# A change to a kernel

A Trainium2 kernel in Tile for eight cores. Each change is traced through the code before it is run; then its result is given, and at the end why.

## The inputs

From the reference program:

~~~python
kernel_name = 'mk_prb_d1_jaxref_r8_a74348'
~~~

The reference program's inputs, by name, type and shape, before any split over the cores:

~~~text
L0_attn_x: bfloat16 [8, 512, 128]
L0_attn_Wqkv: bfloat16 [384, 128]
L0_attn_bqkv: bfloat16 [384]
L0_attn_Wo: bfloat16 [128, 128]
L0_attn_bo: bfloat16 [128]
L0_ffn_Wqkv: bfloat16 [6, 128, 3072]
L0_ffn_q_scale: bfloat16 [6, 64]
L0_ffn_k_scale: bfloat16 [6, 64]
L0_ffn_Wo: bfloat16 [6, 1024, 128]
L0_ffn_ln_g: bfloat16 [6, 128]
L0_ffn_ln_b: bfloat16 [6, 128]
L0_ffn_W1: bfloat16 [6, 128, 682]
L0_ffn_b1: bfloat16 [6, 682]
L0_ffn_W2: bfloat16 [6, 341, 128]
L0_ffn_b2: bfloat16 [6, 128]
~~~

## The kernel

This version passes the check below. Lines that stand in the diff are not repeated here, as marked.

~~~python
import math
import numpy as np
import concourse.bass as bass
import concourse.tile as tile
from concourse import mybir
BF = mybir.dt.bfloat16
F32 = mybir.dt.float32
A = mybir.AluOpType
AF = mybir.ActivationFunctionType
NPBF = mybir.dt.np(BF)
DEPTH, NH, DH, S, D, NI = 6, 16, 64, 512, 128, 341
MB = [(0, 128), (128, 128), (256, 85)]
HT = 256
def input_shard_spec():
    return {"L0_attn_x": (("core_a", "core_b", "hbm"), None, None)}
def _tables():
    half = np.arange(0, DH, 2, dtype=np.float64)
    inv_freq = 1.0 / 10000.0 ** (half / DH)
    t = np.arange(S, dtype=np.float64)
    fr = t[:, None] * inv_freq[None, :]
    base = (half + 0.4 * DH) / (1.4 * DH)
    sc = base[None, :] ** ((t[:, None] - S // 2) / 16.0)
    cos, sin = np.cos(fr).T, np.sin(fr).T
    sc = sc.T
    C = np.concatenate([cos, cos], 0)
    Sg = np.concatenate([-sin, sin], 0)
    s2 = np.concatenate([sc, sc], 0)
    tab = np.stack([C * s2, Sg * s2, C / s2, Sg / s2], 0)
    tab = np.concatenate([tab, tab], 1)
    return tab.astype(NPBF)
def _masks():
    p = np.arange(128) % 64
    i = np.arange(32)
    ok = (p[:, None] >= i[None, :]) & (p[:, None] <= i[None, :] + 32)
    m = np.where(ok, 0.0, -1e30).astype(np.float32)
    full = np.broadcast_to(m[:, None, None, :], (128, 8, 2, 32)).copy()
    first = full.copy()
    first[0:32, :, 0, :] = -1e30
    return np.stack([full, first], 0).reshape(2, 128, 512).astype(NPBF)
def kernel(tc, ins, outs):
    nc = tc.nc
    out = outs[0]
    PS = bass.MemoryType.PSUM
    tabD = nc.inline_tensor(_tables(), name="rot_tables")
    maskD = nc.inline_tensor(_masks(), name="band_masks")
    identD = nc.inline_tensor(np.eye(128).astype(NPBF), name="ident_bf")
    identFD = nc.inline_tensor(np.eye(128).astype(np.float32), name="ident_f32")
    cenD = nc.inline_tensor((np.eye(128) - 1.0 / 128).astype(NPBF), name="center")
    e4 = np.zeros((128, 4, 32), np.float32)
    for pi in range(4):
        for hh in range(2):
            e4[64 * hh:64 * hh + 64, pi, 4 * hh + pi] = 1.0
    e4D = nc.inline_tensor(e4.astype(NPBF), name="onehot_pair")
    oh = np.zeros((128, 16, 32), np.float32)
    for h in range(16):
        oh[0:64, h, 16 * (h % 2) + h // 2] = 1.0
        oh[64:128, h, 16 * (h % 2) + 8 + h // 2] = 1.0
    ohD = nc.inline_tensor(oh.astype(NPBF), name="onehot_head")
    import contextlib
    st = contextlib.ExitStack()
# ... lines 61 to 71 stand in the diff
        nc.sync.dma_start(x_tok[:], ins["L0_attn_x"][0].rearrange("(c p) d -> p c d", p=128))
        ident = cst.tile([128, 128], BF, name="ident")
        nc.sync.dma_start(ident[:], identD[:, :])
        identF = cst.tile([128, 128], F32, name="identF")
        nc.sync.dma_start(identF[:], identFD[:, :])
        wqkv, wo, w1, w2 = [], [], [], []
        Wq, Wod, W1d, W2d = ins["L0_ffn_Wqkv"], ins["L0_ffn_Wo"], ins["L0_ffn_W1"], ins["L0_ffn_W2"]
        def load_layer(l):
            t = wp.tile([128, 3072], BF, name="wqkv_", tag="wqkv")
            nc.sync.dma_start(t[:], Wq[l])
            wqkv.append(t)
            t = wp.tile([128, 8, 128], BF, name="wo_", tag="wo")
            nc.sync.dma_start(t[:], Wod[l].rearrange("(p r) d -> r p d", r=128))
            wo.append(t)
            t = wp.tile([128, 682], BF, name="w1_", tag="w1")
            nc.sync.dma_start(t[:], W1d[l])
            w1.append(t)
            t = wp.tile([128, 3, 128], BF, name="w2_", tag="w2")
            nc.sync.dma_start(t[:, 0:2, :], W2d[l][0:256].rearrange("(m r) d -> r m d", r=128))
            nc.sync.dma_start(t[0:85, 2, :], W2d[l][256:341])
            w2.append(t)
        load_layer(0)
        tabs = cst.tile([128, 4, S], BF, name="tabs")
        nc.sync.dma_start(tabs[:], tabD[:, :, :].rearrange("k p t -> p k t"))
        vp = cst.tile([6, 13, 128], BF, name="vp")
        nc.vector.memset(vp[:], 0.0)
        qs, ks = ins["L0_ffn_q_scale"], ins["L0_ffn_k_scale"]
        for i, src in ((0, qs), (2, ks)):
            for hh in range(2):
                nc.scalar.dma_start(vp[:, i, 64 * hh:64 * hh + 64], src[:, :])
                nc.scalar.dma_start(vp[:, i + 1, 64 * hh:64 * hh + 32], src[:, 32:64])
                nc.scalar.dma_start(vp[:, i + 1, 64 * hh + 32:64 * hh + 64], src[:, 0:32])
        nc.scalar.dma_start(vp[:, 4, :], ins["L0_ffn_ln_g"][:, :])
        nc.scalar.dma_start(vp[:, 5, :], ins["L0_ffn_ln_b"][:, :])
        nc.scalar.dma_start(vp[:, 6, :], ins["L0_ffn_b2"][:, :])
        b1 = ins["L0_ffn_b1"]
        for m, (o, n) in enumerate(MB):
            nc.scalar.dma_start(vp[:, 7 + m, 0:n], b1[:, o:o + n])
            nc.scalar.dma_start(vp[:, 10 + m, 0:n], b1[:, NI + o:NI + o + n])
        masks = cst.tile([128, 2, 512], BF, name="masks")
        nc.sync.dma_start(masks[:], maskD[:, :, :].rearrange("k p t -> p k t"))
        e4t = cst.tile([128, 4, 32], BF, name="e4t")
        nc.sync.dma_start(e4t[:], e4D[:, :, :])
        oht = cst.tile([128, 16, 32], BF, name="oht")
        nc.sync.dma_start(oht[:], ohD[:, :, :])
        cen = cst.tile([128, 128], BF, name="cen")
        nc.sync.dma_start(cen[:], cenD[:, :])
        o128 = cst.tile([128, 128], BF, name="o128")
        nc.vector.memset(o128[:], 1.0 / 128)
        eps = cst.tile([128, 1], F32, name="eps")
        nc.vector.memset(eps[:], 1e-5)
        nb32 = cst.tile([128, 1], F32, name="nb32")
        nc.vector.memset(nb32[:], -32.0 * math.log(2.0))
        nb64 = cst.tile([128, 1], F32, name="nb64")
        nc.vector.memset(nb64[:], -64.0 * math.log(2.0))
        wm = cst.tile([128, 3, 128], BF, name="wm")
        nc.scalar.dma_start(wm[:], ins["L0_attn_Wqkv"][:, :].rearrange("(k p) d -> p k d", p=128))
        wom = cst.tile([128, 16, 32], BF, name="wom")
        nc.gpsimd.memset(wom[:], 0.0)
        nc.scalar.dma_start(wom[:, :, 0:8], ins["L0_attn_Wo"][:, :].rearrange("o (r e) -> o r e", e=8))
        bqk = cst.tile([128, 2, 16], BF, name="bqk")
        nc.gpsimd.memset(bqk[:], 0.0)
        bm = ins["L0_attn_bqkv"][:].rearrange("(r c) -> c r", c=24)
        for g in range(4):
            for i in range(2):
                with nc.allow_non_contiguous_dma(reason="small bias"):
                    nc.scalar.dma_start(bqk[32 * g:32 * g + 8, i, :], bm[8 * i:8 * i + 8, :])
        bv = cst.tile([128, 4, 8], BF, name="bv")
        bvs = ins["L0_attn_bqkv"][:].rearrange("(b g c) -> g b c", g=4, c=24)
        for g in range(4):
            nc.scalar.dma_start(bv[32 * g:32 * g + 32, :, :], bvs[g:g + 1, :, 16:24].to_broadcast([32, 4, 8]))
        bo = cst.tile([128, 1], BF, name="bo")
        nc.scalar.dma_start(bo[:], ins["L0_attn_bo"][:].unsqueeze(1))
        X = [cst.tile([128, S], F32, name=f"X{i}") for i in range(2)]
        xs = [cst.tile([128, S], BF, name=f"xs{i}") for i in range(2)]
# ... lines 147 to 153 stand in the diff
        for c in range(4):
            nc.vector.bn_stats(stt[:, c, :], xf[:, c, :])
            nc.vector.bn_aggr(mv[:, c, :], stt[:, c, :])
# ... lines 157 to 166 stand in the diff
            nc.vector.tensor_copy(xst[0:64, lo:hi], Xt[0:64, lo:hi])
            a = max(lo, 1)
            nc.vector.tensor_copy(xst[64:128, a:hi], Xt[64:128, a - 1:hi - 1])
# ... lines 170 to 176 stand in the diff
        nc.vector.tensor_copy(vec[:], pv_[:, :, 0:6])
        lnb = cst.tile([128, 6], BF, name="lnb")
        nc.vector.tensor_copy(lnb[:], vec[:, 5, :])
        rt, w1g, b1p = [], [], []
        def prep_layer(l):
            if l > 0:
                load_layer(l)
            t = wp.tile([128, 4, S], BF, name="rt_", tag="rt")
            for k in range(4):
                nc.vector.tensor_scalar(t[:, k, :], tabs[:, k, :], vec[:, k, l:l + 1], None, A.mult)
            rt.append(t)
# ... lines 188 to 194 stand in the diff
            t = wp.tile([128, 6], F32, name="b1p_", tag="b1p")
# ... lines 196 to 356 stand in the diff
            nc.gpsimd.memset(wqp[:], 0.0)
            for i in range(2):
                nc.vector.tensor_copy(wqp[:, i, :, 0:8], wT[:, :, 8 * i:8 * i + 8])
            xv = xnT[:].rearrange("p (a g t) -> p g a t", g=4, t=32)
# ... lines 361 to 367 stand in the diff
                                             start=True, stop=True, tile_position=(0, 32 * g), skip_group_check=True)
                    nc.vector.tensor_tensor(qk[i][:, :, 4 * r8:4 * r8 + 4, :].rearrange("p a r t -> p r a t"),
                                            ps[:].rearrange("p r (a t) -> p r a t", t=32),
# ... lines 371 to 377 stand in the diff
                                     rhs=wT[:, rho:16:4, 16:24], start=True, stop=True, tile_position=(0, 32 * rho), skip_group_check=True)
            nc.vector.tensor_tensor(vm[:, :, :, 0:8], ps[:], bv[:].unsqueeze(1).to_broadcast([128, 16, 4, 8]), A.add)
            ones32 = cst.tile([128, 32], BF, name="ones32")
# ... lines 381 to 387 stand in the diff
                                         start=True, stop=True, tile_position=(0, 32 * g), skip_group_check=True)
                nc.vector.tensor_copy(woT[:, 4 * r4:4 * r4 + 4, :], pt[:])
# ... lines 390 to 439 stand in the diff
            cc.wait_inc(recv, 16, acquire=[every[:]])
        nc.sync.dma_start(out.rearrange("b (c p) d -> p b c d", p=128), every[:].rearrange("p b (c d) -> p b c d", c=4))
~~~

## The check

Each version is built for the chip and then run in the instruction-level simulator with its race detector on. The run must end, and the outputs must be finite and agree with the reference within bounds. A version can fail by a data race, a semaphore race, a deadlock, NaN or inf, wrong values, a read of memory that it has not written, or a refusal by the build. The simulator fills memory that was never written with NaN and refuses most reads of bytes that still belong to an earlier tile. Tile gives a tile its slot at its first write; tiles of one tag take their slots in the order in which the code first writes them, while other ready work may be reordered; a deadlock over slots is found when the kernel is built.

## Change 1, to the kernel above

~~~diff
--- before.py
+++ after.py
@@ -61,11 +61,19 @@
     with st:
         cst = st.enter_context(tc.tile_pool(name="cst", bufs=1))
         wp = st.enter_context(tc.tile_pool(name="wp", bufs=2))
+        kp = st.enter_context(tc.tile_pool(name="kp", bufs=2))
         sb = st.enter_context(tc.tile_pool(name="sb", bufs=2))
         sm = st.enter_context(tc.tile_pool(name="sm", bufs=2))
-        big = st.enter_context(tc.tile_pool(name="big", bufs=2, space=PS))
-        p1 = st.enter_context(tc.tile_pool(name="p1", bufs=2, space=PS))
-        pm = st.enter_context(tc.tile_pool(name="pm", bufs=1, space=PS))
+        gen = st.enter_context(tc.tile_pool(name="gen", bufs=3, space=PS))
+        pss = st.enter_context(tc.tile_pool(name="pss", bufs=2, space=PS))
+        ppo = st.enter_context(tc.tile_pool(name="ppo", bufs=2, space=PS))
+        pnd = st.enter_context(tc.tile_pool(name="pnd", bufs=1, space=PS))
+        def act(*a, **k):
+            return nc.scalar.activation(*a, **k)
+        def swap_dma(dst, src):
+            for blk in range(4):
+                o = blk ^ 1
+                nc.sync.dma_start(dst[32 * blk:32 * blk + 32], src[32 * o:32 * o + 32])
         drp = st.enter_context(tc.tile_pool(name="drp", bufs=4, space=bass.MemoryType.DRAM))
         nc.scalar.preload_act_table_set("natural_log_exp_and_others")
         x_tok = cst.tile([128, 4, 128], BF, name="x_tok")
@@ -147,7 +155,7 @@
         xnT = cst.tile([128, S], BF, name="xnT")
         for t in xs:
             nc.vector.memset(t[64:128, 0:1], 0.0)
-        xf = cst.tile([128, 4, 128], F32, name="xf")
+        xf = sb.tile([128, 4, 128], F32, name="xf", tag="rd")
         nc.vector.tensor_copy(xf[:], x_tok[:])
         stt = sm.tile([128, 4, 6], F32, name="stt")
         mv = cst.tile([128, 4, 2], F32, name="mv")
@@ -157,10 +165,10 @@
         rs = cst.tile([128, 4], F32, name="rs")
         nc.scalar.activation(rs[:], mv[:, :, 1], AF.Ln, bias=eps[:])
         nc.scalar.activation(rs[:], rs[:], AF.Exp, scale=-0.5)
-        xn = cst.tile([128, 4, 128], F32, name="xn")
+        xn = sb.tile([128, 4, 128], F32, name="xn", tag="rd")
         for c in range(4):
             nc.vector.tensor_scalar(xn[:, c, :], xf[:, c, :], mv[:, c, 0:1], rs[:, c:c + 1], A.subtract, A.mult)
-            pt = p1.tile([128, 512], F32, name="pt", tag="p1")
+            pt = gen.tile([128, 512], F32, name="pt", tag="gen")
             nc.tensor.transpose(pt[:, 0:128], xn[:, c, :], identF[:])
             nc.vector.tensor_copy(X[0][:, 128 * c:128 * c + 128], pt[:, 0:128])
         def shift_copy(Xt, xst, lo, hi):
@@ -170,7 +178,7 @@
         shift_copy(X[0], xs[0], 0, 256)
         shift_copy(X[0], xs[0], 256, 512)
         nc.vector.tensor_copy(xnT[:], X[0][:])
-        pv_ = p1.tile([128, 13, 8], BF, name="pv_", tag="p1")
+        pv_ = gen.tile([128, 13, 8], BF, name="pv_", tag="gen")
         for i in range(13):
             nc.tensor.transpose(pv_[:, i, 0:6], vp[:, i, :], ident[0:6, 0:6])
         vec = cst.tile([128, 13, 6], F32, name="vec")
@@ -188,7 +196,7 @@
             t = wp.tile([128, 682], BF, name="w1g_", tag="w1g")
             nc.vector.tensor_scalar(t[:], w1[l][:], vec[:, 4, l:l + 1], None, A.mult)
             w1g.append(t)
-            pb = p1.tile([128, 6], F32, name="pb", tag="p1")
+            pb = gen.tile([128, 6], F32, name="pb", tag="gen")
             for m, (o, n) in enumerate(MB):
                 nc.tensor.matmul(pb[0:n, m:m + 1], lhsT=w1[l][:, o:o + n], rhs=lnb[:, l:l + 1], start=True, stop=True)
                 nc.tensor.matmul(pb[0:n, 3 + m:4 + m], lhsT=w1[l][:, NI + o:NI + o + n], rhs=lnb[:, l:l + 1], start=True, stop=True)
@@ -196,161 +204,190 @@
             for m, (o, n) in enumerate(MB):
                 nc.vector.tensor_tensor(t[0:n, m:6:3], pb[0:n, m:6:3], vec[0:n, 7 + m:13:3, l], A.add)
             b1p.append(t)
-        K = [cst.tile([128, 8, 32 + S], BF, name=f"K{i}") for i in range(2)]
+        K = [kp.tile([128, 8, 32 + S], BF, name="K", tag="K") for i in range(2)]
         for t in K:
             nc.gpsimd.memset(t[:, :, 0:32], 0.0)
-        vnat_prev = [None]
-        def half_layer(l, hf):
+        vnat_prev = {}
+        def half_stream(hf):
             lo = HT * hf
-            W = wqkv[l]
-            xsl = xs[0]
-            Kt = K[l % 2]
-            raws, sws, rots = [], [], []
-            n2 = p1.tile([128, HT], F32, name="n2", tag="p1")
-            for kind in range(2):
-                for grp in range(2):
-                    gi = 2 * kind + grp
-                    ps = big.tile([128, 4, HT], F32, name="psqk", tag="big")
-                    for pi in range(4):
-                        col = 1024 * kind + 128 * (4 * grp + pi)
-                        nc.tensor.matmul(ps[:, pi, :], lhsT=W[:, col:col + 128], rhs=xsl[:, lo:lo + HT], start=True, stop=True)
-                    raw = sb.tile([128, 4, HT], BF, name="raw", tag="raw", bufs=5)
-                    nc.scalar.activation(raw[:], ps[:], AF.Copy)
-                    sw = sb.tile([128, 4, HT], BF, name="sw", tag="sw", bufs=3)
-                    for blk in range(4):
-                        src = blk ^ 1
-                        nc.sync.dma_start(sw[32 * blk:32 * blk + 32], raw[32 * src:32 * src + 32])
-                    sq = sb.tile([128, 4, HT], BF, name="sq", tag="sq", bufs=2)
-                    nc.vector.tensor_tensor(sq[:], raw[:], raw[:], A.mult)
-                    for pi in range(4):
-                        nc.tensor.matmul(n2[32 * gi:32 * gi + 32, :], lhsT=e4t[:, pi, :], rhs=sq[:, pi, :],
-                                         start=(pi == 0), stop=(pi == 3), tile_position=(0, 32 * gi), skip_group_check=True)
-                    raws.append(raw)
-                    sws.append(sw)
-            n2s = sm.tile([128, HT], F32, name="n2s")
-            nc.vector.tensor_scalar(n2s[:], n2[:], 1e-24, None, A.max)
-            lg = sm.tile([128, HT], F32, name="lg")
-            nc.scalar.activation(lg[:], n2s[:], AF.Ln)
-            rc = sm.tile([128, HT], BF, name="rc")
-            nc.scalar.activation(rc[:], lg[:], AF.Exp, scale=-0.5)
-            dr = drp.tile([128, HT], BF, name="dr")
-            nc.sync.dma_start(dr[:, :], rc[:])
-            qrot = []
-            for gi in range(4):
-                kind, grp = gi // 2, gi % 2
-                rb = sb.tile([128, 4, HT], BF, name="rb", tag="rb", bufs=3)
-                for hh in range(2):
-                    src = dr[32 * gi + 4 * hh:32 * gi + 4 * hh + 4, :].rearrange("(o a) t -> o (a t)", o=1)
-                    nc.sync.dma_start(rb[64 * hh:64 * hh + 64].rearrange("p a t -> p (a t)"), src.to_broadcast([64, 4 * HT]))
-                tc_ = rt[l][:, 2 * kind, lo:lo + HT].unsqueeze(1).to_broadcast([128, 4, HT])
-                ts_ = rt[l][:, 2 * kind + 1, lo:lo + HT].unsqueeze(1).to_broadcast([128, 4, HT])
-                m1 = sb.tile([128, 4, HT], BF, name="m1", tag="m1", bufs=3)
-                nc.vector.tensor_tensor(m1[:], raws[gi][:], tc_, A.mult)
-                m2 = sb.tile([128, 4, HT], BF, name="m2", tag="m2", bufs=2)
-                nc.vector.tensor_tensor(m2[:], sws[gi][:], ts_, A.mult)
-                nc.vector.tensor_tensor(m1[:], m1[:], m2[:], A.add)
-                if kind == 0:
-                    o = sb.tile([128, 4, HT], BF, name="qrot", tag="qrot", bufs=4)
-                    nc.vector.tensor_tensor(o[:], m1[:], rb[:], A.mult)
-                    qrot.append(o)
-                else:
-                    nc.vector.tensor_tensor(Kt[:, 4 * grp:4 * grp + 4, 32 + lo:32 + lo + HT], m1[:], rb[:], A.mult)
-            att = sb.tile([128, 8, HT], BF, name="att", tag="att", bufs=2)
-            for cc in range(HT // 128):
-                c = lo // 128 + cc
-                pv = big.tile([128, 1024], F32, name="psv", tag="big")
-                for j in range(2):
-                    nc.tensor.matmul(pv[:, 512 * j:512 * j + 512], lhsT=xsl[:, 128 * c:128 * c + 128],
-                                     rhs=W[:, 2048 + 512 * j:2560 + 512 * j], start=True, stop=True)
-                vn = sb.tile([128, 1024], BF, name="vn", tag="vn", bufs=3)
-                nc.scalar.activation(vn[:], pv[:], AF.Copy)
-                vs = sb.tile([128, 1024], BF, name="vs", tag="vs", bufs=2)
-                nc.sync.dma_start(vs[32:128, :], vn[0:96, :])
-                if c == 0:
-                    nc.gpsimd.memset(vs[0:32, :], 0.0)
-                else:
-                    nc.sync.dma_start(vs[0:32, :], vnat_prev[0][96:128, :])
-                vnat_prev[0] = vn
-                ss = big.tile([128, 2, 8, 2, 32], F32, name="pss", tag="big")
-                for hh in range(2):
-                    nc.tensor.matmul(ss[:, hh].rearrange("p a b t -> p (a b t)"), lhsT=ident[:],
-                                     rhs=masks[:, 1 if c == 0 else 0, :], start=True, stop=False, skip_group_check=True)
+            for l in range(DEPTH):
+                W = wqkv[l]
+                xsl = xs[0]
+                Kt = K[l % 2]
+                raws, sws = [], []
+                n2 = gen.tile([128, HT], F32, name="n2", tag="gen")
+                for kind in range(2):
+                    raw8 = sb.tile([128, 8, HT], BF, name="raw", tag="raw", bufs=2)
+                    sw8 = sb.tile([128, 8, HT], BF, name="sw", tag="sw", bufs=2)
+                    for grp in range(2):
+                        gi = 2 * kind + grp
+                        raw = raw8[:, 4 * grp:4 * grp + 4]
+                        for j in range(2):
+                            ps = gen.tile([128, 2, HT], F32, name="psqk", tag="gen")
+                            for i in range(2):
+                                col = 1024 * kind + 128 * (4 * grp + 2 * j + i)
+                                nc.tensor.matmul(ps[:, i, :], lhsT=W[:, col:col + 128], rhs=xsl[:, lo:lo + HT], start=True, stop=True)
+                            act(raw[:, 2 * j:2 * j + 2, :], ps[:], AF.Copy)
+                        sq = sb.tile([128, 4, HT], BF, name="sq", tag="sq", bufs=2)
+                        nc.vector.tensor_tensor(sq[:], raw, raw, A.mult)
+                        for pi in range(4):
+                            nc.tensor.matmul(n2[32 * gi:32 * gi + 32, :], lhsT=e4t[:, pi, :], rhs=sq[:, pi, :],
+                                             start=(pi == 0), stop=(pi == 3), tile_position=(0, 32 * gi), skip_group_check=True)
+                        raws.append(raw)
+                        sws.append(sw8[:, 4 * grp:4 * grp + 4])
+                    swap_dma(sw8, raw8)
+                    yield
+                n2s = sm.tile([128, HT], F32, name="n2s")
+                nc.vector.tensor_scalar(n2s[:], n2[:], 1e-24, None, A.max)
+                lg = sm.tile([128, HT], F32, name="lg")
+                act(lg[:], n2s[:], AF.Ln)
+                rc = sm.tile([128, HT], BF, name="rc")
+                act(rc[:], lg[:], AF.Exp, scale=-0.5)
+                dr = drp.tile([128, HT], BF, name="dr")
+                nc.sync.dma_start(dr[:, :], rc[:])
+                rbs = []
+                for gi in range(4):
+                    rb = sb.tile([128, 4, HT], BF, name="rb", tag="rb", bufs=4)
+                    for hh in range(2):
+                        src = dr[32 * gi + 4 * hh:32 * gi + 4 * hh + 4, :].rearrange("(o a) t -> o (a t)", o=1)
+                        nc.sync.dma_start(rb[64 * hh:64 * hh + 64].rearrange("p a t -> p (a t)"), src.to_broadcast([64, 4 * HT]))
+                    rbs.append(rb)
+                vns, vss = [], []
+                for cc in range(HT // 128):
+                    c = lo // 128 + cc
+                    vn = sb.tile([128, 1024], BF, name="vn", tag="vn", bufs=4)
+                    for j in range(2):
+                        pv = gen.tile([128, 512], F32, name="psv", tag="gen")
+                        nc.tensor.matmul(pv[:], lhsT=xsl[:, 128 * c:128 * c + 128],
+                                         rhs=W[:, 2048 + 512 * j:2560 + 512 * j], start=True, stop=True)
+                        act(vn[:, 512 * j:512 * j + 512], pv[:], AF.Copy)
+                    vs = sb.tile([128, 1024], BF, name="vs", tag="vs", bufs=3)
+                    nc.sync.dma_start(vs[32:128, :], vn[0:96, :])
+                    if c == 0:
+                        nc.gpsimd.memset(vs[0:32, :], 0.0)
+                    else:
+                        nc.sync.dma_start(vs[0:32, :], vnat_prev[(l, c - 1)][96:128, :])
+                    vnat_prev[(l, c)] = vn
+                    vns.append(vn)
+                    vss.append(vs)
+                yield
+                m1s = []
+                for gi in range(4):
+                    kind = gi // 2
+                    tc_ = rt[l][:, 2 * kind, lo:lo + HT].unsqueeze(1).to_broadcast([128, 4, HT])
+                    ts_ = rt[l][:, 2 * kind + 1, lo:lo + HT].unsqueeze(1).to_broadcast([128, 4, HT])
+                    m1 = sb.tile([128, 4, HT], BF, name="m1", tag="m1", bufs=4)
+                    nc.vector.tensor_tensor(m1[:], raws[gi], tc_, A.mult)
+                    m2 = sb.tile([128, 4, HT], BF, name="m2", tag="m2", bufs=2)
+                    nc.vector.tensor_tensor(m2[:], sws[gi], ts_, A.mult)
+                    nc.vector.tensor_tensor(m1[:], m1[:], m2[:], A.add)
+                    m1s.append(m1)
+                    if gi == 1:
+                        yield
+                qrot = []
+                for gi in range(4):
+                    kind, grp = gi // 2, gi % 2
+                    if kind == 0:
+                        o = sb.tile([128, 4, HT], BF, name="qrot", tag="qrot", bufs=4)
+                        nc.vector.tensor_tensor(o[:], m1s[gi][:], rbs[gi][:], A.mult)
+                        qrot.append(o)
+                    else:
+                        nc.vector.tensor_tensor(Kt[:, 4 * grp:4 * grp + 4, 32 + lo:32 + lo + HT], m1s[gi][:], rbs[gi][:], A.mult)
+                yield
+                att = sb.tile([128, 8, HT], BF, name="att", tag="att", bufs=2)
+                pTs, rds = [], []
+                for cc in range(HT // 128):
+                    c = lo // 128 + cc
+                    pT = sb.tile([128, 2, 8, 2, 32], BF, name="pT", tag="pT", bufs=3)
+                    dn = gen.tile([32, 64], F32, name="dn", tag="gen")
+                    sss = []
+                    for hh in range(2):
+                        ss = pss.tile([128, 8, 2, 32], F32, name="ss", tag="ss")
+                        nc.tensor.matmul(ss[:].rearrange("p a b t -> p (a b t)"), lhsT=ident[:],
+                                         rhs=masks[:, 1 if c == 0 else 0, :], start=True, stop=False, skip_group_check=True)
+                        sss.append(ss)
+                    for pair in range(8):
+                        for par in range(2):
+                            for rg in range(2):
+                                for hh in range(2):
+                                    k0 = 128 * c + 32 * par + 64 * rg
+                                    q0 = 128 * cc + 64 * rg + 32 * par
+                                    nc.tensor.matmul(sss[hh][64 * rg:64 * rg + 64, pair, par, :],
+                                                     lhsT=Kt[64 * hh:64 * hh + 64, pair, k0:k0 + 64],
+                                                     rhs=qrot[pair // 4][64 * hh:64 * hh + 64, pair % 4, q0:q0 + 32],
+                                                     start=False, stop=True, tile_position=(64 * hh, 64 * rg), skip_group_check=True)
+                    for hh in range(2):
+                        act(pT[:, hh], sss[hh][:], AF.Exp, scale=8.0)
+                        for pair in range(8):
+                            nc.tensor.matmul(dn[:], lhsT=oht[:, 2 * pair + hh, :], rhs=pT[:, hh, pair].rearrange("p b t -> p (b t)"),
+                                             start=(hh == 0 and pair == 0), stop=(hh == 1 and pair == 7))
+                    dl = sm.tile([32, 64], F32, name="dl")
+                    act(dl[:], dn[:], AF.Ln, scale=2.0 ** -32)
+                    dx = sm.tile([32, 64], F32, name="dx")
+                    act(dx[:], dl[:], AF.Exp, scale=-1.0, bias=nb32[0:32])
+                    dd = drp.tile([32, 64], F32, name="dd")
+                    nc.sync.dma_start(dd[:, :], dx[:])
+                    rd = sb.tile([128, 2, 8, 64], F32, name="rd", tag="rd", bufs=2)
+                    for hh in range(2):
+                        src = dd[16 * hh:16 * hh + 16, :].rearrange("(o a) t -> o (a t)", o=1)
+                        nc.sync.dma_start(rd[64 * hh:64 * hh + 64].rearrange("p r a t -> p (r a t)"), src.to_broadcast([64, 1024]))
+                    pTs.append(pT)
+                    rds.append(rd)
+                    yield
+                for cc in range(HT // 128):
+                    pos = [ppo.tile([128, 8, 64], F32, name="po", tag="po") for _ in range(2)]
+                    for pair in range(8):
+                        for par in range(2):
+                            vt = vns[cc] if par else vss[cc]
+                            for rg in range(2):
+                                for hh in range(2):
+                                    nc.tensor.matmul(pos[rg][64 * hh:64 * hh + 64, pair, 32 * par:32 * par + 32],
+                                                     lhsT=vt[64 * rg:64 * rg + 64, 128 * pair + 64 * hh:128 * pair + 64 * hh + 64],
+                                                     rhs=pTs[cc][64 * rg:64 * rg + 64, hh, pair, par, :],
+                                                     start=True, stop=True, tile_position=(64 * rg, 64 * hh), skip_group_check=True)
+                    for rg in range(2):
+                        nc.vector.tensor_tensor(att[:, :, 128 * cc + 64 * rg:128 * cc + 64 * rg + 64], pos[rg][:], rds[cc][:, rg], A.mult)
+                yield
+                pw = gen.tile([128, HT], F32, name="pw", tag="gen")
                 for pair in range(8):
-                    for par in range(2):
-                        for rg in range(2):
-                            for hh in range(2):
-                                k0 = 128 * c + 32 * par + 64 * rg
-                                q0 = 128 * cc + 64 * rg + 32 * par
-                                nc.tensor.matmul(ss[64 * rg:64 * rg + 64, hh, pair, par, :],
-                                                 lhsT=Kt[64 * hh:64 * hh + 64, pair, k0:k0 + 64],
-                                                 rhs=qrot[pair // 4][64 * hh:64 * hh + 64, pair % 4, q0:q0 + 32],
-                                                 start=False, stop=True, tile_position=(64 * hh, 64 * rg), skip_group_check=True)
-                pT = sb.tile([128, 2, 8, 2, 32], BF, name="pT", tag="pT", bufs=2)
-                nc.scalar.activation(pT[:], ss[:], AF.Exp, scale=8.0)
-                dn = p1.tile([32, 64], F32, name="dn", tag="p1")
-                for h in range(16):
-                    nc.tensor.matmul(dn[:], lhsT=oht[:, h, :], rhs=pT[:, h % 2, h // 2].rearrange("p b t -> p (b t)"),
-                                     start=(h == 0), stop=(h == 15))
-                po = big.tile([128, 2, 8, 64], F32, name="ppo", tag="big")
-                for pair in range(8):
-                    for par in range(2):
-                        vt = vn if par else vs
-                        for rg in range(2):
-                            for hh in range(2):
-                                nc.tensor.matmul(po[64 * hh:64 * hh + 64, rg, pair, 32 * par:32 * par + 32],
-                                                 lhsT=vt[64 * rg:64 * rg + 64, 128 * pair + 64 * hh:128 * pair + 64 * hh + 64],
-                                                 rhs=pT[64 * rg:64 * rg + 64, hh, pair, par, :],
-                                                 start=True, stop=True, tile_position=(64 * rg, 64 * hh), skip_group_check=True)
-                dl = sm.tile([32, 64], F32, name="dl")
-                nc.scalar.activation(dl[:], dn[:], AF.Ln, scale=2.0 ** -32)
-                dx = sm.tile([32, 64], F32, name="dx")
-                nc.scalar.activation(dx[:], dl[:], AF.Exp, scale=-1.0, bias=nb32[0:32])
-                dd = drp.tile([32, 64], F32, name="dd")
-                nc.sync.dma_start(dd[:, :], dx[:])
-                rd = sb.tile([128, 2, 8, 64], F32, name="rd", tag="rd", bufs=2)
-                for hh in range(2):
-                    src = dd[16 * hh:16 * hh + 16, :].rearrange("(o a) t -> o (a t)", o=1)
-                    nc.sync.dma_start(rd[64 * hh:64 * hh + 64].rearrange("p r a t -> p (r a t)"), src.to_broadcast([64, 1024]))
-                for rg in range(2):
-                    nc.vector.tensor_tensor(att[:, :, 128 * cc + 64 * rg:128 * cc + 64 * rg + 64], po[:, rg], rd[:, rg], A.mult)
-            pw = p1.tile([128, HT], F32, name="pw", tag="p1")
-            for pair in range(8):
-                nc.tensor.matmul(pw[:], lhsT=wo[l][:, pair, :], rhs=att[:, pair, :], start=(pair == 0), stop=(pair == 7))
-            Xa, Xb = X[0], X[1]
-            nc.vector.tensor_tensor(Xb[:, lo:lo + HT], pw[:], Xa[:, lo:lo + HT], A.add)
-            xf_ = xs[1]
-            shift_copy(Xb, xf_, lo, lo + HT)
-            pl = p1.tile([128, 2, HT], F32, name="pl", tag="p1")
-            nc.tensor.matmul(pl[:, 0, :], lhsT=cen[:], rhs=xf_[:, lo:lo + HT], start=True, stop=True)
-            sq2 = sm.tile([128, HT], BF, name="sq2")
-            nc.scalar.activation(sq2[:], pl[:, 0, :], AF.Square)
-            nc.tensor.matmul(pl[:, 1, :], lhsT=o128[:], rhs=sq2[:], start=True, stop=True)
-            lv = sm.tile([128, HT], F32, name="lv")
-            nc.scalar.activation(lv[:], pl[:, 1, :], AF.Ln, bias=eps[:])
-            rv = sm.tile([128, HT], F32, name="rv")
-            nc.scalar.activation(rv[:], lv[:], AF.Exp, scale=-0.5)
-            xh = sm.tile([128, HT], BF, name="xh")
-            nc.vector.tensor_tensor(xh[:], pl[:, 0, :], rv[:], A.mult)
-            hT = sb.tile([128, 3, HT], BF, name="hT", tag="hT", bufs=2)
-            for m, (o, n) in enumerate(MB):
-                ph = p1.tile([128, 2, HT], F32, name="ph", tag="p1")
-                nc.tensor.matmul(ph[0:n, 0, :], lhsT=w1g[l][:, o:o + n], rhs=xh[:], start=True, stop=True)
-                nc.tensor.matmul(ph[0:n, 1, :], lhsT=w1g[l][:, NI + o:NI + o + n], rhs=xh[:], start=True, stop=True)
-                gl = sm.tile([128, HT], BF, name="gl")
-                nc.scalar.activation(gl[0:n, :], ph[0:n, 1, :], AF.Gelu, bias=b1p[l][0:n, 3 + m:4 + m])
-                nc.vector.scalar_tensor_tensor(hT[0:n, m, :], ph[0:n, 0, :], b1p[l][0:n, m:m + 1], gl[0:n, :], A.add, A.mult)
-            nc.scalar.preload_act_table_set("natural_log_exp_and_others")
-            p2 = p1.tile([128, HT], F32, name="p2", tag="p1")
-            for m, (o, n) in enumerate(MB):
-                nc.tensor.matmul(p2[:], lhsT=w2[l][0:n, m, :], rhs=hT[0:n, m, :], start=(m == 0), stop=(m == 2))
-            nc.vector.scalar_tensor_tensor(Xa[:, lo:lo + HT], p2[:], vec[:, 6, l:l + 1], Xb[:, lo:lo + HT], A.add, A.add)
-            if l < DEPTH - 1:
-                shift_copy(Xa, xs[0], lo, lo + HT)
+                    nc.tensor.matmul(pw[:], lhsT=wo[l][:, pair, :], rhs=att[:, pair, :], start=(pair == 0), stop=(pair == 7))
+                Xa, Xb = X[0], X[1]
+                nc.vector.tensor_tensor(Xb[:, lo:lo + HT], pw[:], Xa[:, lo:lo + HT], A.add)
+                xf_ = xs[1]
+                shift_copy(Xb, xf_, lo, lo + HT)
+                pl = gen.tile([128, 2, HT], F32, name="pl", tag="gen")
+                nc.tensor.matmul(pl[:, 0, :], lhsT=cen[:], rhs=xf_[:, lo:lo + HT], start=True, stop=True)
+                sq2 = sm.tile([128, HT], BF, name="sq2")
+                act(sq2[:], pl[:, 0, :], AF.Square)
+                nc.tensor.matmul(pl[:, 1, :], lhsT=o128[:], rhs=sq2[:], start=True, stop=True)
+                lv = sm.tile([128, HT], F32, name="lv")
+                act(lv[:], pl[:, 1, :], AF.Ln, bias=eps[:])
+                rv = sm.tile([128, HT], F32, name="rv")
+                act(rv[:], lv[:], AF.Exp, scale=-0.5)
+                xh = sm.tile([128, HT], BF, name="xh")
+                nc.vector.tensor_tensor(xh[:], pl[:, 0, :], rv[:], A.mult)
+                yield
+                hT = sb.tile([128, 3, HT], BF, name="hT", tag="hT", bufs=2)
+                for m, (o, n) in enumerate(MB):
+                    ph = gen.tile([128, 2, HT], F32, name="ph", tag="gen")
+                    nc.tensor.matmul(ph[0:n, 1, :], lhsT=w1g[l][:, NI + o:NI + o + n], rhs=xh[:], start=True, stop=True)
+                    nc.tensor.matmul(ph[0:n, 0, :], lhsT=w1g[l][:, o:o + n], rhs=xh[:], start=True, stop=True)
+                    gl = sm.tile([128, HT], BF, name="gl", bufs=3)
+                    act(gl[0:n, :], ph[0:n, 1, :], AF.Gelu, bias=b1p[l][0:n, 3 + m:4 + m])
+                    nc.vector.scalar_tensor_tensor(hT[0:n, m, :], ph[0:n, 0, :], b1p[l][0:n, m:m + 1], gl[0:n, :], A.add, A.mult)
+                nc.scalar.preload_act_table_set("natural_log_exp_and_others")
+                p2 = gen.tile([128, HT], F32, name="p2", tag="gen")
+                for m, (o, n) in enumerate(MB):
+                    nc.tensor.matmul(p2[:], lhsT=w2[l][0:n, m, :], rhs=hT[0:n, m, :], start=(m == 0), stop=(m == 2))
+                nc.vector.scalar_tensor_tensor(Xa[:, lo:lo + HT], p2[:], vec[:, 6, l:l + 1], Xb[:, lo:lo + HT], A.add, A.add)
+                if l < DEPTH - 1:
+                    shift_copy(Xa, xs[0], lo, lo + HT)
+                yield
         attnT = cst.tile([128, S], F32, name="attnT")
         def main_attn():
             wT = cst.tile([128, 16, 24], BF, name="wT")
             for k in range(3):
-                pt = p1.tile([128, 128], BF, name="ptb", tag="p1")
+                pt = gen.tile([128, 128], BF, name="ptb", tag="gen")
                 nc.tensor.transpose(pt[:], wm[:, k, :], ident[:])
                 nc.vector.tensor_copy(wT[:].rearrange("p r c -> p (r c)")[:, 128 * k:128 * k + 128], pt[:])
             wqp = cst.tile([128, 2, 16, 32], BF, name="wqp")
@@ -361,7 +398,7 @@
             qk = [cst.tile([128, 4, 16, 32], BF, name=f"qkm{i}") for i in range(2)]
             for i in range(2):
                 for r8 in range(4):
-                    ps = pm.tile([128, 4, 128], F32, name="pmq", tag="pm0")
+                    ps = pss.tile([128, 4, 128], F32, name="pmq", tag="ss")
                     for r in range(4):
                         for g in range(4):
                             nc.tensor.matmul(ps[32 * g:32 * g + 32, r, :], lhsT=wqp[:, i, 4 * r8 + r, :], rhs=xv[:, g],
@@ -371,7 +408,7 @@
                                             bqk[:, i, 4 * r8:4 * r8 + 4].unsqueeze(2).unsqueeze(3).to_broadcast([128, 4, 4, 32]), A.add)
             vm = cst.tile([128, 16, 4, 32], BF, name="vm")
             nc.gpsimd.memset(vm[:], 0.0)
-            ps = pm.tile([128, 16, 4, 8], F32, name="pmv", tag="pm0")
+            ps = pss.tile([128, 16, 4, 8], F32, name="pmv", tag="ss")
             for h in range(16):
                 for rho in range(4):
                     nc.tensor.matmul(ps[32 * rho:32 * rho + 32, h], lhsT=xnT[:, 32 * h:32 * h + 32],
@@ -381,7 +418,7 @@
             nc.vector.memset(ones32[:], 1.0)
             woT = cst.tile([128, 16, 128], BF, name="woT")
             for r4 in range(4):
-                pt = pm.tile([128, 4, 128], F32, name="pmw", tag="pm0")
+                pt = pss.tile([128, 4, 128], F32, name="pmw", tag="ss")
                 for r in range(4):
                     for g in range(4):
                         nc.tensor.matmul(pt[32 * g:32 * g + 32, r, :], lhsT=wom[:, 4 * r4 + r, :], rhs=ident[:],
@@ -390,50 +427,62 @@
             bof = cst.tile([128, 1], F32, name="bof")
             nc.vector.tensor_copy(bof[:], bo[:])
             vals = cst.tile([128, 4, 16, 32], BF, name="vals")
+            yield
+            vflat = vals[:].rearrange("p a r t -> p a (r t)")
             for a in range(4):
-                num = pm.tile([128, 512], F32, name="num", tag="pm0")
-                den = p1.tile([128, 512], F32, name="den", tag="p1")
-                for g in range(4):
-                    h = 4 * a + g
-                    for b in range(4):
-                        s_ = pm.tile([128, 512], F32, name="pms", tag="pm1")
-                        nc.tensor.matmul(s_[:], lhsT=qk[1][32 * g:32 * g + 32, a, 4 * b:4 * b + 4, :].rearrange("p r t -> p (r t)"),
-                                         rhs=qk[0][32 * g:32 * g + 32, a, :, :].rearrange("p r t -> p (r t)"),
-                                         start=True, stop=True, tile_position=(32 * g, 0))
-                        pe = sb.tile([128, 512], BF, name="pe", tag="pe", bufs=3)
-                        nc.scalar.activation(pe[:], s_[:], AF.Exp, scale=1.0 / math.sqrt(8.0))
-                        nc.tensor.matmul(num[32 * g:32 * g + 32, :], lhsT=vm[:, h, b, :], rhs=pe[:], start=(b == 0), stop=(b == 3),
-                                         tile_position=(0, 32 * g), skip_group_check=True)
-                        nc.tensor.matmul(den[32 * g:32 * g + 32, :], lhsT=ones32[:], rhs=pe[:], start=(b == 0), stop=(b == 3),
-                                         tile_position=(0, 32 * g), skip_group_check=True)
-                l_ = sm.tile([128, 512], F32, name="l_", bufs=1)
-                nc.scalar.activation(l_[:], den[:], AF.Ln, scale=2.0 ** -64)
-                nc.scalar.activation(l_[:], l_[:], AF.Exp, scale=-1.0, bias=nb64[:])
-                nc.vector.tensor_tensor(vals[:, a].rearrange("p r t -> p (r t)"), num[:], l_[:], A.mult)
+                for qh in range(2):
+                    nd = pnd.tile([128, 2, 256], F32, name="nd", tag="nd")
+                    for g in range(4):
+                        h = 4 * a + g
+                        qv = qk[0][32 * g:32 * g + 32, a, 8 * qh:8 * qh + 8, :].rearrange("p r t -> p (r t)")
+                        for b2 in range(2):
+                            s_ = pss.tile([128, 2, 256], F32, name="pms", tag="ss")
+                            for j in range(2):
+                                b = 2 * b2 + j
+                                nc.tensor.matmul(s_[:, j, :], lhsT=qk[1][32 * g:32 * g + 32, a, 4 * b:4 * b + 4, :].rearrange("p r t -> p (r t)"),
+                                                 rhs=qv, start=True, stop=True, tile_position=(32 * g, 0))
+                            pe = sb.tile([128, 2, 256], BF, name="pe", tag="pe", bufs=3)
+                            act(pe[:], s_[:], AF.Exp, scale=1.0 / math.sqrt(8.0))
+                            for j in range(2):
+                                b = 2 * b2 + j
+                                nc.tensor.matmul(nd[32 * g:32 * g + 32, 0, :], lhsT=vm[:, h, b, :], rhs=pe[:, j, :], start=(b == 0), stop=False,
+                                                 tile_position=(0, 32 * g), skip_group_check=True)
+                                nc.tensor.matmul(nd[32 * g:32 * g + 32, 1, :], lhsT=ones32[:], rhs=pe[:, j, :], start=False, stop=(b == 3),
+                                                 tile_position=(0, 32 * g), skip_group_check=True)
+                            yield
+                    l_ = sm.tile([128, 256], F32, name="l_", bufs=1)
+                    act(l_[:], nd[:, 1, :], AF.Ln, scale=2.0 ** -64)
+                    act(l_[:], l_[:], AF.Exp, scale=-1.0, bias=nb64[:])
+                    nc.vector.tensor_tensor(vflat[:, a, 256 * qh:256 * qh + 256], nd[:, 0, :], l_[:], A.mult)
             for g in range(4):
-                pg = pm.tile([128, 4, 32], F32, name="pg", tag="pm0")
+                pg = pnd.tile([128, 4, 32], F32, name="pg", tag="nd")
                 for r in range(16):
                     nc.tensor.matmul(pg[:], lhsT=woT[32 * g:32 * g + 32, r, :], rhs=vals[32 * g:32 * g + 32, :, r, :],
                                      start=(r == 0), stop=(r == 15), tile_position=(32 * g, 0))
                 nc.vector.tensor_scalar(attnT[:].rearrange("p (a g t) -> p g a t", g=4, t=32)[:, g], pg[:], bof[:], None, A.add)
+        NSTEP = 10
         prep_layer(0)
-        for l in range(DEPTH):
-            for hf in range(S // HT):
-                half_layer(l, hf)
-            if l == 0:
-                p0 = tc.cur_priority
-                tc.cur_priority = p0 + 2000
-                main_attn()
-                tc.cur_priority = p0
-            if l + 1 < DEPTH:
-                prep_layer(l + 1)
+        sa, sb_, sm_ = half_stream(0), half_stream(1), main_attn()
+        LAG = 5
+        with tc.manual_schedule(engines={mybir.EngineType.Activation}):
+            for i in range(NSTEP * DEPTH + LAG):
+                if i % NSTEP == NSTEP // 2 and i // NSTEP + 1 < DEPTH:
+                    prep_layer(i // NSTEP + 1)
+                next(sa, None)
+                if i >= LAG:
+                    next(sb_, None)
+                if i >= 3:
+                    next(sm_, None)
+            for s_ in (sa, sb_, sm_):
+                for _ in s_:
+                    pass
         mine = cst.tile([128, 4, 128], BF, name="mine")
         nc.vector.tensor_tensor(attnT[:], attnT[:], X[0][:], A.add)
         for c in range(4):
-            pt = p1.tile([128, 128], F32, name="ptf", tag="p1")
+            pt = gen.tile([128, 128], F32, name="ptf", tag="gen")
             nc.tensor.transpose(pt[:], attnT[:, 128 * c:128 * c + 128], identF[:])
-            nc.vector.tensor_tensor(mine[:, c, :], pt[:], xf[:, c, :], A.add)
-        every = cst.tile([128, 8, 512], BF, name="every")
+            nc.vector.tensor_tensor(mine[:, c, :], pt[:], x_tok[:, c, :], A.add)
+        every = kp.tile([128, 8, 512], BF, name="every", tag="K")
         with tc.collective(replica_groups=[list(range(8))], shared_outs=[every[:]], sems=1) as cc:
             (recv,) = cc.sems
             cc.remote_dma_broadcast_einops(every[:], mine[:].rearrange("p c d -> p (c d)"), remote_sem=recv, repeat="R p f -> S p R f")
~~~

### Trace

1. Hunks in order.
   - Pools: adds SBUF pool `kp` (2). PSUM becomes `gen` (3), `pss` (2), `ppo` (2), `pnd` (1). Adds helpers `act` and `swap_dma`.
   - `xf` and `xn` move from `cst` to `sb`, tag `rd`. `pt`, `pv_`, `pb` move to `gen`.
   - `K` moves to `kp`, tag `K`.
   - `half_layer` becomes the generator `half_stream`: tags raw, sw, sq, rb, vn, vs, m1, m2, qrot, att, pT, rd, hT; PSUM tags gen, ss, po.
   - `main_attn` becomes a generator; `num` and `den` become halves of one `nd` bank; `pmq`, `pmv`, `pmw` go to `ss`, `pg` to `nd`.
   - Driver: two streams with `LAG = 5`, under `manual_schedule` for Activation.
   - Tail: `x_tok` replaces `xf`; `every` takes tag `K`.

2. PSUM space. The largest tiles are `psqk` 2·256·4 = 2048 B, `ss` 8·2·32·4 = 2048 B, `po` 8·64·4 = 2048 B and `nd` 2048 B, one bank each. 3+2+2+1 = 8 banks, exactly all of them.

3. SBUF space, per partition.
   - `sb`: raw, sw, rb, m1, qrot, vn, att, rd at 8192 each = 65536. sq 4096, m2 4096, vs 6144, pT 6144, hT 3072, pe 3072. Sum 92160.
   - `wp`: 15840·2 = 31680. `kp`: 8704·2 = 17408. `sm`: about 15040. `cst`: about 49200.
   - Total about 205500 B, against about 208 KiB. It fits by over 7 KB.

4. Step numbering. Yields per layer: kind 0, kind 1, after V, gi==1, after qrot, cc 0, cc 1, after po, before hT, end. That is ten, matching `NSTEP = 10`. Call them steps 0 to 9. Stream a runs step s at i = 10l+s, stream b five trips later. 65 trips give b its 60 steps; the drain loops finish `main_attn`, which has 1+64 yields and gets 62 trips.

5. Does `n2` starve `gen`? It lives from step 0 to step 2 in one of three slots. At i = 10..12 a holds `n2` while b is in steps 5, 6, 7, using only `dn`. At i = 5..7 the roles swap. Each other gen tile (`pt`, `pv_`, `psqk`, `psv`, `pw`, `pl`, `ph`, `p2`, `pb`, `ptb`, `ptf`) has its last reader before the second next one in the code. Code order never needs more than three, and Tile allocates from a free pool, so a held `n2` does not block the others.

6. SBUF tags held over yields.
   - raw, sw: two tiles from step 0 to step 4. At i = 5 a is past them before b's step 0. Two suffice.
   - rb: four, steps 2 to 4. m1: four, steps 3 to 4. qrot: two of four, steps 4 to 6. pT: two of three; rd: two of two, steps 5 to 7; the other stream is five steps away.
   - vn: allocated in step 2, read to step 7. At i = 12 a's step 2 comes before b's step 7, so 2+2 = 4, equal to `bufs=4`.

7. vs at the same place: `bufs=3`, yet 2+2 = 4 in code order. At i = 12 a's second `vs` must wait for one of b's two, which are released by b's step 7, later in the code. Does b's step 7 depend on that wait? It needs `pTs`, `vns`, `vss`, `rds`, `po` and `att`; all of their producers come from i ≤ 11. It holds only TensorE matmuls and VectorE multiplies, and neither engine is named in `manual_schedule`. ACT order is no link either: `act(vn[:, 512 * j:512 * j + 512], pv[:], AF.Copy)` precedes the blocked `nc.sync.dma_start(vs[32:128, :], vn[0:96, :])`, and step 7 has no ACT instruction. Step 7 is ready work that may pass the blocked DMA, releases a slot, and the wait ends. At i = 7 the reverse case does not arise, since a's step 7 precedes b's step 2.

8. Fixed ACT order elsewhere. Every ACT input comes from earlier code, and apart from step 7 every slot wait is on a release by earlier code. The earliest outstanding ACT instruction can therefore always become ready.

9. Weights, `wp` bufs=2. Layer 2 loads at i = 15; b's last use of layer 0 is step 9 at i = 14. `prep_layer(1)` at i = 5 precedes a's first use at i = 10.

10. K halves. Layer l, stream b reads K columns from 256, of which 256..287 come from a, written at i = 10l+4 and read at 10l+10. Stream a overwrites that tile at 10l+24. `vnat_prev[(l, 1)]` is set at 10l+2 and read at 10l+7. For `shift_copy`, b needs column 255 of `Xb` (written 10l+8, read 10l+13, rewritten 10l+18) and of `Xa` (10l+9, 10l+14, 10l+19). The code order gives layer-l values each time.

11. PE row tiles. `sss[hh]` takes row tile 64·hh, so each row tile has its own bank; `pos[rg]` takes row tile 64·rg, again its own bank. The Trainium skill's PSUM page says different row tiles may not write one bank at once, and this layout keeps them apart.

12. `nd`: is the denominator wrong with `start=False` throughout? `start=(b == 0)` on column half 0 clears the written bits of the whole bank on quadrant g, as the same page states. The first den matmul then overwrites half 1, and b = 1..3 add. No second start falls in that quadrant until the tile is done. The order matters: num precedes den in code on one TensorE queue, and Tile keeps queue order for two TensorE accesses of one bank. Other g values are other quadrants.

13. Values. The head index `2 * pair + hh` with `pT[:, hh, pair]` is the old `h`, `h % 2`, `h // 2`. Each `ss` gets the mask over all 512 columns first, then adds. `xf` was a copy of `x_tok`, so the final add keeps its values; `xf` is released from tag `rd` after `xn`. `vflat` columns 256·qh match rows 8·qh of `qk[0]`. `swap_dma` moves the same 32-partition blocks.

14. `every` on a K slot. Can a peer write it while this core still reads K? 8·512·2 = 8192 B fits in 8704. The tile is named in `shared_outs=[every[:]]`, so the collective knows it as its output; its slot follows K's release after layer 4, and collectives carry ready signals that peers wait for. The inner mechanism is not visible, so this is the remaining uncertainty.

15. Weighing. No step gives a certain fault. The riskiest accesses are the third `vs` buffer, closed by step 7 needing nothing behind the blocked DMA, and `every` on K's slot, closed by `shared_outs`. The forecast is a pass, with some doubt for a deadlock or a remote write race.

Verdict before the run: it passes the check (chance of passing: 77 in 100).

### Result

The version passed the check.

## Why change 1 passed

A near version read memory that it had not written, or went out of bounds:

~~~text
concourse.bass_interp.WorkerFailure: Worker process crashed during simulation: 1 (exit code 1), 2 (exit code 1), 3 (exit code 1), 4 (exit code 1), 5 (exit code 1), 6 (exit code 1), 7 (exit code 1), 8 (exit code 1)
Worker 1 raised ValueError: raw_290: access pattern [[65536, 2], [1, 32768]] at element offset 32768, with 2-byte elements, spans bytes [0, 65536) of each partition, counted from the tensor's first byte there, but the tensor's bytes there are [0, 2048). On trn2 a run past the end does not wrap into the next partition: it lands on whatever is allocated after the tensor in the same one. Keep the access inside the tensor, or allocate one tensor that covers the whole range
[cut]
~~~

From that version to this one (the hunks that bear on the fault; 3 others are left out):

~~~diff
--- before.py
+++ after.py
@@ -72,8 +72,7 @@
             return nc.scalar.activation(*a, **k)
         def swap_dma(dst, src):
-            d = dst[:].rearrange("(h s p) a t -> s h p (a t)", s=2, p=32)
-            r = src[:].rearrange("(h s p) a t -> s h p (a t)", s=2, p=32)
-            for k in range(2):
-                nc.sync.dma_start(d[k], r[1 - k])
+            for blk in range(4):
+                o = blk ^ 1
+                nc.sync.dma_start(dst[32 * blk:32 * blk + 32], src[32 * o:32 * o + 32])
         drp = st.enter_context(tc.tile_pool(name="drp", bufs=4, space=bass.MemoryType.DRAM))
         nc.scalar.preload_act_table_set("natural_log_exp_and_others")
~~~

The easiest place to break was `swap_dma`, which exchanges blocks of 32 partitions. It now uses `nc.sync.dma_start(dst[32 * blk:32 * blk + 32], src[32 * o:32 * o + 32])`, so each operand names its partitions in dim 0 alone. Its later dims stay inside one row: 8·256·2 = 4096 B of `raw8` or `sw8`.

The near version rearranged with `"(h s p) a t -> s h p (a t)"`. After `r[1 - k]` the leading dim is `h`, and `p`, a step of whole partitions, comes later. The message's numbers match this. A row of 4·256 = 1024 elements makes 32 partitions 32768 elements, which is the offset of `r[1]`. The step of `h` is 64·1024 = 65536. `p` and `(a t)` merge into `[1, 32768]`, a run of 65536 B where the tensor has 2048 B.

The deciding rule is in the message, and the Trainium skill's DMA page agrees: the partition comes from dim 0 only, and later steps run on in the same partition's row. What the near version would do on a chip is not run.

The second risk is the slot wait on `vs` with `bufs=3`. The PV step that releases a slot holds only TensorE matmuls and VectorE multiplies, and the ACT instructions that make its inputs come earlier in the code than the wait, so ACT's manual order cannot block it.

The trace in hindsight. Steps 7 and 8 decided the forecast by closing the slot waits of the two interleaved streams. Step 13 touched the place that broke the near version but checked only that the "same 32-partition blocks" move; it did not test whether the partitions sit in dim 0, so the main risk closed without its reason.

Step 7 is false where it says of `po` and `att` that "all of their producers come from i ≤ 11". Both are first written in b's step 7 itself, at i = 12. Its conclusion stands, since `po` slots were released by a's step 7 at i = 7, and `att` has two slots, of which a's was released by its step 8 at i = 8.

Step 14 left open how the collective's ready signals follow the release of K's slot. The pass settles the doubt over a deadlock over slots, which is found when the kernel is built, and in the simulator the doubt over `every` on a K slot; it does not settle the latter for a chip.

To carry over. When a change rewrites a DMA that swaps partition blocks, check that each SBUF operand carries its partitions in dim 0 alone and that its later dims stay within the tile's row.
